# A change to a kernel

A Trainium2 kernel in raw Bass. Each change is traced through the code before it is run; then its result is given, and at the end why.

## The inputs

From the reference program:

~~~python
kernel_name = 'mk_conv_preact_d4_conv_nhwc768_r4_5d7ad4'
~~~

The reference program's inputs, by name, type and shape:

~~~text
x: float32 [8, 32, 32, 192]
L0_conv_w_qkv: float32 [192, 576]
L0_conv_b_qkv: float32 [576]
L0_conv_w_proj: float32 [192, 192]
L0_conv_b_proj: float32 [192]
L0_conv_rel_pos_h: float32 [63, 16]
L0_conv_rel_pos_w: float32 [63, 16]
L1_conv_registers: float32 [16, 192]
L1_conv_qkv_w: float32 [576, 192]
L1_conv_qkv_b: float32 [576]
L1_conv_out_w: float32 [192, 192]
L1_conv_out_b: float32 [192]
L2_conv_qkv_w: float32 [576, 192]
L2_conv_qkv_b: float32 [576]
L2_conv_proj_w: float32 [192, 192]
L2_conv_proj_b: float32 [192]
L2_conv_rel_pos_h: float32 [63, 16]
L2_conv_rel_pos_w: float32 [63, 16]
L3_conv_sin: float32 [32, 32, 16]
L3_conv_cos: float32 [32, 32, 16]
L3_conv_mask: float32 [12, 1024, 1024]
L3_conv_wq: float32 [192, 192]
L3_conv_bq: float32 [192]
L3_conv_wk: float32 [192, 192]
L3_conv_bk: float32 [192]
L3_conv_wv: float32 [192, 192]
L3_conv_bv: float32 [192]
L3_conv_lepe_w: float32 [5, 5, 1, 192]
L3_conv_lepe_b: float32 [192]
L3_conv_wo: float32 [192, 192]
L3_conv_bo: float32 [192]
~~~

## The kernel

This version passes the check below. Parts that the changes do not touch are left out, as marked.

~~~python
from contextlib import ExitStack
import numpy as np
import concourse.bass as bass
from concourse import mybir
ALU = mybir.AluOpType
ACT = mybir.ActivationFunctionType
AX = mybir.AxisListType
F32, BF16 = mybir.dt.float32, mybir.dt.bfloat16
P = 128
IMAGES, SIDE, CHANNELS, HEADS = 8, 32, 192, 12
TOKENS = SIDE * SIDE
DIM = CHANNELS // HEADS
GROUPS = 3
G = HEADS // GROUPS
HALF = CHANNELS // 2
CHUNKS = TOKENS // P
TILES = CHUNKS * G
Q = 32
BANK = 512
SCALE = float(DIM) ** -0.5
# ... lines 21 to 28 left out
def alone(eng):
    eng.nop(nofuse=True)
def need(eng, sem, value, solo=False):
    if isinstance(value, int) and value <= 0:
        return
    eng.wait_ge(sem, value)
    if solo:
        alone(eng)
def images(eng, body):
    body(0, 0, False)
    body(1, 1, False)
    with eng.Fori(1, IMAGES // 2 - 1) as p:
        body(2 * p, 0, False)
        body(2 * p + 1, 1, False)
    body(IMAGES - 2, 0, False)
    body(IMAGES - 1, 1, True)
def normalise_block(nc, sems, name, x_in, xn_out, stream_out, bias, gavg, lepe=None):
    with ExitStack() as ctx:
        def sb(n, shape):
            return ctx.enter_context(nc.sbuf_tensor(f"{name}_{n}", shape, F32))
        def sem(n):
            return sems.enter_context(nc.semaphore(f"{name}_{n}"))
        X2 = sb("x", [HALF, 2, 2, TOKENS])
        XN2 = sb("xn", [HALF, 2, 2, TOKENS])
        ST2 = sb("stream", [HALF, 2, 2, TOKENS])
# ... lines 54 to 78 left out
            wv_sb = sb("wv", [HALF, 2, CHANNELS])
            bv_sb = sb("bv", [HALF, 2])
            lw_sb = sb("lw", [HALF, 2, TAPS * TAPS])
            lb_sb = sb("lb", [HALF, 2])
            wo_sb = sb("wo", [HALF, 2, CHANNELS])
# ... lines 84 to 93 left out
        block = ctx.enter_context(nc.Block())
# ... lines 95 to 207 left out
        def _(act):
            act.wait_ge(loaded_c, 16 * consts)
            if lepe:
                act.wait_ge(pad_set, 1)
            def image(b, slot, last):
                X, ST = X2[:, slot], ST2[:, slot]
                act.wait_ge(loaded_x, 16 * b + 16)
                alone(act)
                need(act, stored_st, 16 * (b - 1), solo=True)
                nc.scalar.activation(ST[:, 0, :], X[:, 0, :], ACT.Identity, bias=bias_sb[:, 0:1])
                nc.scalar.activation(ST[:, 1, :], X[:, 1, :], ACT.Identity, bias=bias_sb[:, 1:2]).then_inc(st_ready, 1)
                if lepe:
                    act.wait_ge(v_ready, b + 1)
                    for m in range(2):
                        nc.scalar.activation(VP[:, m, 2:2 + SIDE, 2:2 + SIDE],
                                             ps_v[0:HALF, 2 * m:2 * m + 2, :].rearrange("p a (y x) -> p (a y) x", x=SIDE),
                                             ACT.Identity, bias=bv_sb[:, m:m + 1]).then_inc(v_padded, 1)
            images(act, image)
        @block.gpsimd
        def _(pool):
            nc.gpsimd.memset(power[:], -0.5).then_inc(powered, 1)
            pool.wait_ge(powered, 1)
            with pool.Fori(0, IMAGES) as b:
                pool.wait_ge(power_set, b + 1)
                nc.gpsimd.tensor_tensor(rstd[:], var[:], power[:], ALU.pow).then_inc(powered, 1)
def attend_block(nc, sems, name, kind, xn, stream, w, ident):
    rel, window, rotary = kind == "rel", kind == "window", kind == "rotary"
# ... lines 235 to 237 left out
    SLOTS = 4 if window else 2
    PROBS = 2 if rotary else 4
    PTSLOTS = 5 if rotary else 8
    UNITS = GROUPS * IMAGES
    YS = 1 if rotary else 2
    LAG = 0 if rotary else 1
    WIDTHS = [BANK, BANK] + ([P] if window else [])
    PIECES = len(WIDTHS)
    STARTS = [BANK * i for i in range(PIECES)]
    with ExitStack() as ctx:
        def sb(n, shape, dt=F32):
            return ctx.enter_context(nc.sbuf_tensor(f"{name}_{n}", shape, dt))
        def sem(n):
            return sems.enter_context(nc.semaphore(f"{name}_{n}"))
        S = ctx.enter_context(nc.psum_tensor(f"{name}_S", [P, SLOTS, KEYS], F32))
        PT = ctx.enter_context(nc.psum_tensor(f"{name}_PT", [P, 2, BANK], F32))
        O = ctx.enter_context(nc.psum_tensor(f"{name}_O", [P, BANK], F32))
        M = ctx.enter_context(nc.psum_tensor(f"{name}_M", [P, BANK], F32))
        ident_sb = sb("ident", [P, P])
        wo_sb = sb("wo", [P, CHANNELS])
        wv_sb = sb("wv", [HALF, 2, G * DIM])
        bv_sb = sb("bv", [G * DIM, 1])
        XTOK = BANK if rotary else KTOK
        X = sb("X", [HALF, 2, XTOK])
        PTS = sb("PTS", [P, PTSLOTS, KEYS])
        OSB = sb("OSB", [P, BANK])
        Y = sb("Y", [HALF, YS, BANK])
        VT = OSB[0:G * DIM, :] if rotary else sb("VT", [G * DIM, BANK])[:]
        V = sb("V", [P, 2, VC, G, DIM])
        PROB = sb("PROB", [P, PROBS, KEYS])
        nmax = sb("nmax", [P, 4])
        sums = sb("sums", [P, TILES])
        inverse = sb("inverse", [P, TILES // 2])
        KK = sb("KK", [P if rel else DIM * len(PAIRS), 2, G, KTOK], BF16)
        if rel:
# ... lines 273 to 275 left out
            QC = sb("QC", [DIM, G, TOKENS])
            RHW = sb("RHW", [2 * Q, G, TOKENS])
            RP = sb("RP", [2 * Q, PARTS, G, TOKENS], BF16)
            tab_h = sb("tab_h", [DIM, 2 * SIDE - 1])
            tab_w = sb("tab_w", [DIM, 2 * SIDE - 1])
        else:
            QQ = sb("QQ", [DIM * len(PAIRS), G, TOKENS], BF16)
        whole = sb("whole", [P, BANK])
        inverse_wide = (whole if rotary else sb("inverse_wide", [P, BANK]))[:].rearrange("p (t x) -> p t x", x=Q)
# ... lines 285 to 299 left out
        NW = len(weights)
# ... lines 301 to 308 left out
        consts_loaded = sem("consts_loaded")
        loaded = sem("loaded")
# ... lines 311 to 322 left out
        SPLIT_STEPS, REL_STEPS = 4, 3 * G if rel else 0
        UNIT_STEPS = SPLIT_STEPS * PIECES + REL_STEPS
# ... lines 325 to 328 left out
        s_ready = sem("s_ready")
        max_done = sem("max_done")
        exp_done = sem("exp_done")
        turned = sem("turned")
        evac_dve, evac_act = sem("evac_dve"), sem("evac_act")
        pv_done = sem("pv_done")
        o_out = sem("o_out")
        wo_loaded = sem("wo_loaded")
        y_stored = [sem(f"y_stored{s}") for s in range(YS)]
# ... lines 338 to 340 left out
        LOADS = NW + (3 if rotary else 1)
# ... lines 342 to 355 left out
        jobs = []
        def job(step, pe, dve=(), act=()):
            jobs.append((step, pe, list(dve), list(act)))
        def project(w_sb, rows, half):
            def run(n, par):
                cols = slice(STARTS[half], STARTS[half] + WIDTHS[half])
                if rotary:
                    cols = slice(0, BANK)
                    if half == 1:
                        nc.tensor.wait_ge(loaded_more, 16 * 3 * (n + 1))
                        alone(nc.tensor)
                for k in range(2):
                    last = nc.tensor.matmul(M[0:rows, 0:cols.stop - cols.start], w_sb[:, k, :], X[:, k, cols],
                                            start=k == 0, stop=k == 1)
                return last
            return run
# ... lines 372 to 401 left out
                    lambda par: nc.vector.tensor_scalar(whole[:], M[:], weights["bqk"][:, 0:1], None, ALU.add)])
# ... lines 403 to 462 left out
        TAIL_AT = {22: (0, 0), 24: (0, 1), 26: (0, 2)}
        TAIL_AFTER = {3: (1, 0), 4: (1, 1), 6: (1, 2)}
# ... lines 465 to 472 left out
        block = ctx.enter_context(nc.Block())
# ... lines 474 to 596 left out
            def unit(hg, b):
                n = hg * IMAGES + b + 2
                store_outputs(hg, b, 0)
                if rel:
                    split_pieces(n)
                    store_outputs(hg, b, 1)
                    split_relative(n)
                else:
                    store_outputs(hg, b, 1)
                    split_pieces(n)
# ... lines 607 to 629 left out
        def _(pe):
            def scores(u, par, tiles):
# ... lines 632 to 651 left out
                for one in todo:
                    for out_, q_, k_, *ends in one:
                        start, stop = ends or (True, True)
                        last = nc.tensor.matmul(out_, q_, k_, start=start, stop=stop)
                    last.then_inc(s_ready, 1)
            def turn(u, t):
                T = TILES * u + t
                pe.wait_ge(exp_done, T + 1)
                for h in range(TURNS):
# ... lines 661 to 666 left out
                    for j in range(4):
                        k = BANK * h + P * j
                        last = nc.tensor.transpose(PT[:, bank, P * j:P * j + P], PROB[:, t % PROBS, k:k + P], ident_sb[:])
                    last.then_inc(turned, 1)
            def output(u, par, c):
# ... lines 672 to 679 left out
                for i, (vj, j) in enumerate(blocks):
                    for g in range(G):
                        last = nc.tensor.matmul(O[Q * g:Q * g + DIM, P * (c % 4):P * (c % 4) + P], V[:, par, vj, g, :],
# ... lines 683 to 692 left out
            def tail(n, half, which, before):
                before()
                if which == 0:
                    pe.wait_ge(tail_dve, 4 * n + 2 * half + 1)
                    alone(pe)
                    for cc in range(4):
                        last = nc.tensor.matmul(M[:, P * cc:P * cc + P],
                                                inverse_wide[:, G * cc:G * cc + G, :].rearrange("p g x -> p (g x)"),
                                                ident_sb[:], start=True, stop=True)
                else:
# ... lines 703 to 707 left out
                    last = nc.tensor.matmul(M[0:HALF, :], wo_sb[:, m * HALF:(m + 1) * HALF],
                                            OSB[:], start=True, stop=True)
                last.then_inc(tail_ready, 1)
            def prologue():
                pe.wait_ge(consts_loaded, 16 * len(const))
                pe.wait_ge(w_scaled, PREPARED)
                for j in range(NJ):
                    prep(0, 0, j, (lambda j=j: prep_out(pe, 0, j - 1)) if j else (lambda: None))
            def body(u, par, first, last):
# ... lines 717 to 728 left out
                for t in range(TILES):
# ... lines 730 to 739 left out
                    if t in TAIL_AFTER and not first:
                        half, which = TAIL_AFTER[t]
# ... lines 742 to 747 left out
                    if t in TAIL_AT:
                        half, which = TAIL_AT[t]
                        tail(u, half, which, before)
                        before = lambda half=half, which=which: tail_out(pe, u, half, which)
            def epilogue():
                n = UNITS - 1
                output(n, 1, CHUNKS - 1)
                before = lambda: tail_out(pe, n, 0, 2)
                for half, which in TAIL_AFTER.values():
                    tail(n, half, which, before)
                    before = lambda half=half, which=which: tail_out(pe, n, half, which)
            pairs(pe, prologue, body, epilogue)
        @block.vector
        def _(eng):
            def scale_k(n):
                eng.wait_ge(loaded, 16 * LOADS * (n + 1))
                for ap in scaled:
                    last = nc.vector.tensor_scalar(ap, ap, SCALE, None, ALU.mult)
                last.then_inc(w_scaled, 1)
            def prep(n, par, j):
# ... lines 768 to 770 left out
                done = sum(count_dve[:j])
                for f in jobs[j][2]:
                    if f == "wait":
                        eng.wait_ge(prep_dve, PD * n + done)
# ... lines 775 to 780 left out
            def invert(n, half, split_before=0):
# ... lines 782 to 784 left out
                nc.vector.reciprocal(inverse[:], sums[:, 16 * half:16 * half + 16]).then_inc(inverted, 1)
# ... lines 786 to 788 left out
            def tail(n, half, which):
                if which:
                    return
                eng.wait_ge(o_out, 2 * n + half + 1)
                eng.wait_ge(tail_ready, 6 * n + 3 * half + 1)
                nc.vector.tensor_tensor(OSB[:], M[:], OSB[:], ALU.mult).then_inc(tail_dve, 1)
            def row_max(u, t):
                c, g = divmod(t, G)
                T = TILES * u + t
                eng.wait_ge(s_ready, T + 1)
                if rel:
                    nc.vector.tensor_reduce(nmax[:, t % 4:t % 4 + 1], S[:, t % SLOTS, :], AX.X, ALU.max,
                                            negate=True).then_inc(max_done, 1)
                    return
                need(eng, turned, TURNS * (T - PROBS + 1))
                if window:
                    add = mask_sb[:, 0 if c == 0 else 2 if c == CHUNKS - 1 else 1, :]
                else:
                    add = mask_sb[:, g, c, :]
                    if g == 0 and c % (CHUNKS // 2) == 0:
                        eng.wait_ge(mask_loaded[c // (CHUNKS // 2)], MASKS * (u + 1))
# ... lines 810 to 813 left out
            def evacuate(u, par, t):
# ... lines 815 to 817 left out
                eng.wait_ge(turned, TURNS * (TILES * u + t) + 1)
                if g == 0 or (rotary and g == 1):
                    pts_free(eng, u, par, t)
                nc.vector.tensor_copy(PTS[:, pts_slot(par, t), 0:BANK], PT[:, 0, :]).then_inc(evac_dve, 1)
            def prologue():
                nc.vector.memset(O[:], 0.0).then_inc(w_scaled, 1)
                eng.wait_ge(consts_loaded, 16 * len(const))
                if rel:
                    nc.vector.tensor_copy(KREL[:], PROB[:, 1, :]).then_inc(w_scaled, 1)
                    for p in range(2):
                        for g in range(G):
                            nc.vector.tensor_copy(KK[96:P, p, g, :], PROB[96:P, 0, :]).then_inc(w_scaled, 1)
                scale_k(0)
                for j in range(NJ):
                    prep(0, 0, j)
            def body(u, par, first, last):
# ... lines 834 to 854 left out
            def epilogue():
                n = UNITS - 1
                invert(n, 1)
                tail(n, 1, 0)
            pairs(eng, prologue, body, epilogue)
        @block.scalar
        def _(act):
# ... lines 862 to 867 left out
            def tail(n, half, which):
                if not which:
                    return
                k = 2 * half + which - 1
                act.wait_ge(tail_ready, 6 * n + 3 * half + which + 1)
                need(act, y_stored[k % YS], 16 * (4 // YS * n + k // YS))
                nc.scalar.copy(Y[:, k % YS, :], M[0:HALF, :]).then_inc(tail_act, 1)
            def exponential(u, t):
                T = TILES * u + t
                act.wait_ge(max_done, T + 1)
                if rel:
                    need(act, turned, TURNS * (T - PROBS + 1))
                src = S[:, t % SLOTS, :] if rel else PROB[:, t % PROBS, :]
                nc.scalar.activation(PROB[:, t % PROBS, :], src, ACT.Exp, bias=nmax[:, t % 4:t % 4 + 1],
                                     scale=1.0 if rel else -1.0, accum_out=sums[:, t:t + 1]).then_inc(exp_done, 1)
            def evacuate(u, par, t):
# ... lines 884 to 886 left out
                act.wait_ge(turned, TURNS * (TILES * u + t + 1))
# ... lines 888 to 890 left out
                nc.scalar.copy(PTS[:, pts_slot(par, t), k0:k0 + BANK], PT[:, 1, :]).then_inc(evac_act, 1)
            def outputs(u, half):
                act.wait_ge(pv_done, CHUNKS * u + 4 * half + 4)
                nc.scalar.copy(OSB[:], O[:]).then_inc(o_out, 1)
            def prologue():
                for j in range(NJ):
                    prep(0, 0, j)
            def body(u, par, first, last):
                exponential(u, 0)
                for t in range(TILES):
                    if t + 1 < TILES:
                        exponential(u, t + 1)
                    if t == 2 and not first:
                        outputs(u - 1, 1)
                    if t - 1 in TAIL_AFTER and not first:
                        tail(u - 1, *TAIL_AFTER[t - 1])
                    if t - 1 in job_at and not last:
                        prep(u + 1, 1 - par, job_at[t - 1])
                    if t - 1 in TAIL_AT:
                        tail(u, *TAIL_AT[t - 1])
                    if t == (20 if rotary else 18):
                        outputs(u, 0)
                    evacuate(u, par, t)
            def epilogue():
                n = UNITS - 1
                outputs(n, 1)
# ... lines 917 to 922 stand in the diff
    xn = scratch("xn_scratch")
    streams = [scratch(f"stream{i}") for i in range(3)] + [out]
    x = a["x"]
    sems = ExitStack()
    for i, kind in enumerate(("rel", "window", "rel", "rotary")):
        pre = f"L{i}_"
# ... lines 929 to 935 stand in the diff
    return w.reshape(2, HALF, -1).transpose(1, 0, 2)
def _by_group(w):
    return _halves(w).reshape(HALF, 2, GROUPS, G * DIM).transpose(2, 0, 1, 3)
def _spread_heads(w):
    z = np.zeros(w.shape[:-1] + (G, Q), w.dtype)
    z[..., 0:DIM] = w.reshape(w.shape[:-1] + (G, DIM))
    return z.reshape(w.shape[:-1] + (P,))
def _turn_pairs(w):
    return w.reshape(w.shape[:-1] + (-1, 2))[..., ::-1].reshape(w.shape)
def _layouts(inp):
    f = np.float32
    a = {}
    a["x"] = inp["x"].reshape(IMAGES, TOKENS, 2, HALF).transpose(0, 3, 2, 1)
    a["ident"] = np.eye(P, dtype=f)
# ... lines 950 to 955 left out
    wo = {0: inp["L0_conv_w_proj"], 1: inp["L1_conv_out_w"].T, 2: inp["L2_conv_proj_w"].T, 3: inp["L3_conv_wo"].T}
    bo = {0: inp["L0_conv_b_proj"], 1: inp["L1_conv_out_b"], 2: inp["L2_conv_proj_b"], 3: inp["L3_conv_bo"]}
    for i in range(4):
        if i == 3:
            (wq, wk, wv), (bq, bk, bv) = qkv[3], bias[3]
        else:
            wq, wk, wv = (qkv[i][:, n * CHANNELS:(n + 1) * CHANNELS] for n in range(3))
            bq, bk, bv = (bias[i][n * CHANNELS:(n + 1) * CHANNELS] for n in range(3))
        def by(b):
            return b.reshape(GROUPS, G * DIM)
        p = f"L{i}_"
        a[p + "wv"], a[p + "bv"] = _by_group(wv), by(bv)[:, :, None]
        a[p + "wo"] = _spread_heads(wo[i].T.reshape(CHANNELS, GROUPS, G * DIM).transpose(1, 0, 2)).transpose(0, 2, 1)
        a[p + "bo"] = bo[i].reshape(2, HALF).T
        if i in (0, 2):
            a[p + "wqk"] = np.concatenate([_by_group(wq), _by_group(wk)], axis=-1)
# ... lines 972 to 983 stand in the diff
                    a[p + "w" + n] = np.concatenate([_by_group(turned(wq)), _by_group(turned(wk))], axis=-1)
                    a[p + "b" + n] = np.concatenate([by(turned(bq)), by(turned(bk))], axis=-1)[:, :, None]
        if i == 1:
            regs = np.zeros((CHANNELS, P), f)
            regs[:, 0:REGS] = inp["L1_conv_registers"].T
            a[p + "regs"] = _halves(regs)
            mask = np.full((P, 3, KEYS_W), -1e30, f)
            for n, c, k0 in ((0, 0, 0), (1, 1, 0), (2, CHUNKS - 1, CHUNKS - 3)):
                q, k = P * c + np.arange(P), P * k0 + np.arange(3 * P)
                ok = np.ones((P, 3 * P), bool)
                for qi, ki in ((q // SIDE, k // SIDE), (q % SIDE, k % SIDE)):
                    start = np.clip(qi - WINDOW // 2, 0, SIDE - WINDOW)[:, None]
                    ok &= (ki[None, :] >= start) & (ki[None, :] < start + WINDOW)
                mask[:, n, 0:3 * P][ok] = 0
# ... lines 998 to 1020 left out
~~~

## The check

Each version is built for the chip and then run in the instruction-level simulator with its race detector on. The run must end, and the outputs must be finite and agree with the reference within bounds. A version can fail by a data race, a semaphore race, a deadlock, NaN or inf, wrong values, a read of memory that it has not written, or a refusal by the build. The simulator fills memory that was never written with NaN and refuses most reads of bytes that still belong to an earlier tile.

## Change 1, to the kernel above

~~~diff
--- before.py
+++ after.py
@@ -917,6 +917,561 @@
                 tail(n, 1, 1)
                 tail(n, 1, 2)
             pairs(act, prologue, body, epilogue)
+def attend_rel(nc, sems, name, xn, stream, w, ident):
+    UNITS = GROUPS * IMAGES
+    STEPS = 2 * CHUNKS
+    RING, PRING = 3, 4
+    AHEAD = 12
+    JOBS = {1: ("sel1", "qk0"), 2: ("inv1", "qk1"), 3: ("v",), 4: ("nm1", "wo10"), 5: ("wo11",), 6: ("rel0",),
+            8: ("rel1",), 9: ("sel0", "rel2"), 10: ("rel3",), 11: ("inv0",), 12: ("nm0", "wo00"), 13: ("wo01",)}
+    ORDER = [n for s in range(STEPS) for n in
+             [("st", s, pr, sd) for pr in range(2) for sd in range(2)] + list(JOBS.get(s, ()))]
+    AT = {n: i for i, n in enumerate(ORDER)}
+    BY_DVE = ("sel0", "sel1", "inv0", "inv1", "qk0", "qk1", "v")
+    TAIL1 = {"sel1", "inv1", "wo10", "wo11"}
+    MADE = {"qk0", "qk1", "rel0", "rel1", "rel2", "rel3"}
+    SKIP = {0: TAIL1, UNITS - 2: MADE, UNITS - 1: MADE | {"v", "nm0"}, UNITS: set(ORDER) - TAIL1}
+    START = [("qk0", 0), ("qk1", 0)] + [(f"rel{r}", 0) for r in range(4)] + [("qk0", 1), ("qk1", 1), ("v", 0)] + [
+        (f"rel{r}", 1) for r in range(4)] + [("nm0", 0)]
+    assert len(ORDER) % RING == 0
+    def kind(n):
+        return "dve" if n in BY_DVE else "act"
+    def tally(names, k):
+        return sum(k in ("pe", kind(n)) for n in names)
+    def used(u):
+        skip = SKIP.get(u, ()) if isinstance(u, int) else ()
+        return [n for n in ORDER if n not in skip]
+    def base(u, k):
+        started = tally([n for n, _ in START], k)
+        if isinstance(u, int) and u == 0:
+            return started
+        if isinstance(u, int) and u >= UNITS - 1:
+            return base(u - 1, k) + tally(used(u - 1), k)
+        return tally(ORDER, k) * u + started - tally(TAIL1, k)
+    def upto(u, n, k):
+        mine = used(u)
+        return base(u, k) + tally(mine[:mine.index(n) + 1], k)
+    def begun(n, v, k):
+        return tally([m for m, _ in START[:START.index((n, v)) + 1]], k)
+    def slot(n):
+        return AT[n] % RING
+    with ExitStack() as ctx:
+        def sb(n, shape):
+            return ctx.enter_context(nc.sbuf_tensor(f"{name}_{n}", shape, F32))
+        def sem(n):
+            return sems.enter_context(nc.semaphore(f"{name}_{n}"))
+        S = ctx.enter_context(nc.psum_tensor(f"{name}_S", [P, 2, 2, BANK], F32))
+        T = ctx.enter_context(nc.psum_tensor(f"{name}_T", [P, RING, BANK], F32))
+        O = ctx.enter_context(nc.psum_tensor(f"{name}_O", [P, BANK], F32))
+        QX = sb("QX", [P, 2, 2, 2, TOKENS])
+        KX = sb("KX", [P, 2, 2, TOKENS])
+        PROB = sb("PROB", [P, PRING, G, BANK])
+        V = sb("V", [P, 2, CHUNKS, G, 2 * DIM])
+        X = sb("X", [HALF, 2, 2, TOKENS])
+        whole = sb("whole", [P, 2, TOKENS])
+        QC = sb("QC", [DIM, G, TOKENS])
+        RL = sb("RL", [P, 4, BANK])
+        RF = sb("RF", [P, G, BANK])
+        OSB = sb("OSB", [P, BANK])
+        Y = sb("Y", [HALF, 2, BANK])
+        nmp = sb("nmp", [P, 2, 4, G, 2])
+        nm = sb("nm", [P, 2, 4, G])
+        MR = sb("MR", [G, 2, BANK])
+        inverse = sb("inverse", [P, 4 * G])
+        inverse_wide = sb("inverse_wide", [P, BANK])
+        ident_sb = sb("ident", [P, P])
+        tab_h = sb("tab_h", [DIM, 2 * SIDE - 1])
+        tab_w = sb("tab_w", [DIM, SIDE, SIDE])
+        tab_d = sb("tab_d", [DIM, SIDE, SIDE])
+        factor = sb("factor", [P, 1])
+        wqk_sb = sb("wqk", [HALF, 2, 2, P])
+        bqk_sb = sb("bqk", [P, 2, 1])
+        wv_sb = sb("wv", [HALF, 2, 2, G * DIM])
+        bv_sb = sb("bv", [P, 2, G * DIM])
+        wo_sb = sb("wo", [P, CHANNELS])
+        consts_loaded = sem("consts_loaded")
+        set_up = sem("set_up")
+        loaded = sem("loaded")
+        qc_moved = sem("qc_moved")
+        k_moved = sem("k_moved")
+        rows_moved = [sem(f"rows{h}_moved") for h in range(2)]
+        nm_moved = sem("nm_moved")
+        t_ready = sem("t_ready")
+        t_dve, t_act = sem("t_dve"), sem("t_act")
+        s_ready, s_done = sem("s_ready"), sem("s_done")
+        nm_ready = sem("nm_ready")
+        pv_done = sem("pv_done")
+        o_out = sem("o_out")
+        permuted = sem("permuted")
+        widened = sem("widened")
+        wo_loaded = sem("wo_loaded")
+        y_stored = [sem(f"y{s}_stored") for s in range(2)]
+        out_of = {"act": t_act, "dve": t_dve}
+        LOADS, ROWS = 16 * 5, 16 * 10
+        CONSTS = 16 * 5
+        SETUP = 3
+        def images(eng, body):
+            for hg in range(GROUPS):
+                first = 4 if hg == 0 else 0
+                for b in range(first):
+                    body(hg, b, b % 2)
+                with eng.Fori(first // 2, IMAGES // 2) as p:
+                    for par in range(2):
+                        body(hg, 2 * p + par, par)
+        block = ctx.enter_context(nc.Block())
+        @block.sync
+        def _(sp):
+            sp.dma_start(ident_sb[:], ident).then_inc(consts_loaded, 16)
+            sp.dma_start(tab_h[:], w["tab_h"]).then_inc(consts_loaded, 16)
+            sp.dma_start(tab_w[:], w["tab_w"]).then_inc(consts_loaded, 16)
+            for sd in range(2):
+                sp.dma_start(KX[64 * sd:64 * sd + 64].rearrange("p a b t -> p (a b) t"),
+                             w["ones"].unsqueeze(1).to_broadcast([64, 4, TOKENS])).then_inc(consts_loaded, 16)
+            def load(hg, b, par):
+                sp.dma_start(X[:, par], xn[b]).then_inc(loaded, 16)
+                sp.dma_start(wqk_sb[:, par], w["wqk"][hg]).then_inc(loaded, 16)
+                sp.dma_start(bqk_sb[:, par], w["bqk"][hg]).then_inc(loaded, 16)
+                sp.dma_start(wv_sb[:, par], w["wv"][hg]).then_inc(loaded, 16)
+                sp.dma_start(bv_sb[:, par], w["bvb"][hg]).then_inc(loaded, 16)
+            def lines(v, par, ready):
+                sp.wait_ge(t_dve, ready)
+                alone(sp)
+                for g in range(G):
+                    sp.dma_start(QC[:, g], whole[DIM * g:DIM * g + DIM, par]).then_inc(qc_moved, 16)
+            def maxima(u, par, qh, ready):
+                sp.wait_ge(t_act, ready)
+                alone(sp)
+                for g in range(G):
+                    row, cols = 64 * (g % 2) + 63, slice(qh * BANK, (qh + 1) * BANK)
+                    sp.dma_start(QX[row:row + 1, par, g // 2, :, cols],
+                                 MR[g:g + 1, qh].unsqueeze(1).to_broadcast([1, 2, BANK])).then_inc(nm_moved, 16)
+            def rows(v, par, half):
+                cols = slice(half * BANK, (half + 1) * BANK)
+                for sd in range(2):
+                    for j in range(2):
+                        sp.dma_start(QX[64 * sd:64 * sd + 16, par, :, j, cols],
+                                     RF[64 * half + 16 * j:64 * half + 16 * j + 16, sd:G:2]).then_inc(rows_moved[half], 16)
+                    for pr in range(2):
+                        sp.dma_start(QX[64 * sd + 32:64 * sd + 64, par, pr, :, cols],
+                                     RF[64 * half + 32:64 * half + 64, 2 * pr + sd].unsqueeze(1).to_broadcast([32, 2, BANK])
+                                     ).then_inc(rows_moved[half], 16)
+                    for pr in range(2):
+                        g = 2 * pr + sd
+                        sp.dma_start(QX[64 * sd + 16:64 * sd + 32, par, pr, :, cols],
+                                     whole[DIM * g:DIM * g + DIM, par, cols].unsqueeze(1).to_broadcast([DIM, 2, BANK])
+                                     ).then_inc(rows_moved[half], 16)
+            def keys(v, par):
+                for g in range(G):
+                    at = 64 * (g % 2) + 16
+                    sp.dma_start(KX[at:at + DIM, par, g // 2], whole[64 + DIM * g:64 + DIM * g + DIM, par]
+                                 ).then_inc(k_moved, 16)
+            def section(n, par, bring):
+                v, u = n - 1, n - 3
+                fixed = isinstance(n, int)
+                made, early, turned = not fixed or n <= UNITS, fixed and n <= 2, not fixed or 2 < n < UNITS + 2
+                if made:
+                    lines(v, 1 - par, begun("qk1", v, "dve") if early else upto(u, "qk1", "dve"))
+                if not early:
+                    maxima(u, 1 - par, 1, upto(u, "nm1", "act"))
+                if bring:
+                    if early:
+                        need(sp, t_ready, begun("v", 0, "pe") if n == 2 else 0)
+                    else:
+                        sp.wait_ge(t_ready, upto(u, "v", "pe"))
+                    alone(sp)
+                    bring()
+                if early and n == 2:
+                    maxima(0, 0, 0, begun("nm0", 0, "act"))
+                elif turned:
+                    maxima(n - 2, par, 0, upto(u, "nm0", "act"))
+                if made:
+                    sp.wait_ge(permuted, 16 * (v + 1))
+                    if not early:
+                        sp.wait_ge(t_ready, upto(u, ("st", CHUNKS - 1, 1, 1), "pe"))
+                    alone(sp)
+                    rows(v, 1 - par, 0)
+                    if not early:
+                        sp.wait_ge(t_ready, upto(u, ("st", STEPS - 1, 1, 1), "pe"))
+                        alone(sp)
+                    keys(v, 1 - par)
+                    rows(v, 1 - par, 1)
+            def image(hg, b, par):
+                n = hg * IMAGES + b
+                if isinstance(n, int) and n == 0:
+                    load(0, 0, 0)
+                else:
+                    section(n, par, lambda: load(hg, b, par))
+            images(sp, image)
+            for n in range(UNITS, UNITS + 3):
+                section(n, n % 2, None)
+        @block.gpsimd
+        def _(pool):
+            def permute(v, r, ready):
+                pool.wait_ge(t_act, ready)
+                if r == 0:
+                    for half in range(2):
+                        need(pool, rows_moved[half], ROWS * v)
+                alone(pool)
+                for quad in range(4):
+                    lines = slice(32 * quad, 32 * quad + 32)
+                    if quad % 2 == 0:
+                        src = RL[lines, r].rearrange("p (i g x) -> p i g x", g=G, x=SIDE)
+                        dst = RF[lines].rearrange("p g (i x) -> p i g x", x=SIDE)[:, 4 * r:4 * r + 4]
+                    else:
+                        src = RL[lines, r].rearrange("p (x g y) -> p x g y", g=G, y=16)
+                        dst = RF[lines].rearrange("p g (y x) -> p x g y", x=SIDE)[:, 8 * r:8 * r + 8]
+                    nc.gpsimd.tensor_copy(dst, src).then_inc(permuted, 1)
+            def widen(ready):
+                pool.wait_ge(t_dve, ready)
+                alone(pool)
+                nc.gpsimd.tensor_copy(inverse_wide[:].rearrange("p (t x) -> p t x", x=Q),
+                                      inverse[:].unsqueeze(2).to_broadcast([P, 4 * G, Q])).then_inc(widened, 1)
+            def store(b, half, ready):
+                for m in range(2):
+                    pool.wait_ge(t_act, ready[m])
+                    alone(pool)
+                    pool.dma_start(stream[b][:, m, half * BANK:(half + 1) * BANK], Y[:, m],
+                                   accum_op=ALU.add).then_inc(y_stored[m], 16)
+            def unit(hg, b, more):
+                u = hg * IMAGES + b
+                need(pool, t_ready, upto(u, "wo11", "pe") if not isinstance(u, int) or u else 0, solo=True)
+                pool.dma_start(wo_sb[:], w["wo"][hg]).then_inc(wo_loaded, 16)
+                if more:
+                    for r in range(2):
+                        permute(u + 2, r, upto(u, f"rel{r}", "act"))
+                widen(upto(u, "sel0", "dve"))
+                if more:
+                    for r in range(2, 4):
+                        permute(u + 2, r, upto(u, f"rel{r}", "act"))
+                store(b, 0, [upto(u, f"wo0{m}", "act") for m in range(2)])
+                widen(upto(u + 1, "sel1", "dve"))
+                store(b, 1, [upto(u + 1, f"wo1{m}", "act") for m in range(2)])
+            for v in range(2):
+                for r in range(4):
+                    permute(v, r, begun(f"rel{r}", v, "act"))
+            for hg in range(GROUPS):
+                last = hg == GROUPS - 1
+                if hg == 0:
+                    unit(0, 0, True)
+                with pool.Fori(int(hg == 0), IMAGES - 2 if last else IMAGES) as b:
+                    unit(hg, b, True)
+                if last:
+                    for b in range(IMAGES - 2, IMAGES):
+                        unit(hg, b, False)
+            for done in y_stored:
+                pool.wait_ge(done, 16 * 2 * UNITS)
+        def bodies(eng, prologue, body, epilogue):
+            prologue()
+            body(0, 0)
+            body(1, 1)
+            with eng.Fori(1, UNITS // 2 - 1) as p:
+                body(2 * p, 0)
+                body(2 * p + 1, 1)
+            body(UNITS - 2, 0)
+            body(UNITS - 1, 1)
+            epilogue()
+        def is_last(u):
+            return isinstance(u, int) and u == UNITS - 1
+        def maxed(u, par, s):
+            if s < STEPS - AHEAD:
+                return u, par, s + AHEAD
+            return u + 1, 1 - par, s - (STEPS - AHEAD)
+        @block.tensor
+        def _(pe):
+            def free(u, *names):
+                waits = {}
+                for n in names:
+                    mine = used(u)
+                    i = AT[n] - RING
+                    while i >= 0 and ORDER[i] not in mine:
+                        i -= RING
+                    if i >= 0:
+                        k = kind(ORDER[i])
+                        waits[k] = upto(u, ORDER[i], k)
+                    elif isinstance(u, int) and u == 0:
+                        for k in ("act", "dve"):
+                            waits.setdefault(k, base(0, k))
+                    else:
+                        back = used(u - 1)
+                        i += len(ORDER)
+                        while ORDER[i] not in back:
+                            i -= RING
+                        k = kind(ORDER[i])
+                        if k not in waits:
+                            waits[k] = upto(u - 1, ORDER[i], k)
+                        else:
+                            waits[k] = upto(u - 1, ORDER[i], k)
+                for k, value in waits.items():
+                    pe.wait_ge(out_of[k], value)
+            def transposed(u, par, s, pr):
+                qh, kc = divmod(s, CHUNKS)
+                free(u, ("st", s, pr, 0), ("st", s, pr, 1))
+                if pr == 0 and kc == 0:
+                    pe.wait_ge(nm_moved, 64 * (2 * u + qh + 1))
+                alone(pe)
+                for sd in range(2):
+                    lines = slice(64 * sd, 64 * sd + 64)
+                    nc.tensor.matmul(T[:, slot(("st", s, pr, sd))], KX[lines, par, pr, P * kc:P * kc + P],
+                                     QX[lines, par, pr, kc // 4, qh * BANK:(qh + 1) * BANK],
+                                     start=True, stop=True).then_inc(t_ready, 1)
+            def straight(w_, par, m, pr):
+                c, kh = divmod(m, 2)
+                need(pe, s_done, 32 * w_ + 2 * m + pr - 1)
+                if pr == 0 and m == 0:
+                    pe.wait_ge(k_moved, 64 * (w_ + 1))
+                if pr == 0 and m % 8 == 0:
+                    pe.wait_ge(rows_moved[m // 8], ROWS * (w_ + 1))
+                alone(pe)
+                for sd in range(2):
+                    lines = slice(64 * sd, 64 * sd + 64)
+                    nc.tensor.matmul(S[:, pr, sd], QX[lines, par, pr, kh, P * c:P * c + P],
+                                     KX[lines, par, pr, kh * BANK:(kh + 1) * BANK],
+                                     start=True, stop=True).then_inc(s_ready, 1)
+            def values(u, par, s):
+                qh, kc = divmod(s, CHUNKS)
+                pe.wait_ge(t_act, upto(u, ("st", s, 1, 1), "act"))
+                if kc == 0:
+                    need(pe, o_out, 2 * u + qh)
+                alone(pe)
+                for g in range(G):
+                    last = nc.tensor.matmul(O[Q * g:Q * g + Q], V[:, par, kc, g], PROB[:, s % PRING, g],
+                                            start=kc == 0, stop=kc == CHUNKS - 1)
+                last.then_inc(pv_done, 1)
+            def project(v, par, half, to):
+                pe.wait_ge(loaded, LOADS * (v + 1))
+                alone(pe)
+                for k in range(2):
+                    last = nc.tensor.matmul(T[:, to], wqk_sb[:, par, k], X[:, par, k, half * BANK:(half + 1) * BANK],
+                                            start=k == 0, stop=k == 1)
+                last.then_inc(t_ready, 1)
+            def project_v(par, to):
+                alone(pe)
+                for kc in range(CHUNKS):
+                    for k in range(2):
+                        last = nc.tensor.matmul(T[:, to, 64 * kc:64 * kc + 64], X[:, par, k, P * kc:P * kc + P],
+                                                wv_sb[:, par, k], start=k == 0, stop=k == 1)
+                last.then_inc(t_ready, 1)
+            def relative(v, r, to):
+                pe.wait_ge(qc_moved, 64 * (v + 1))
+                alone(pe)
+                for a in range(8):
+                    for half in range(2):
+                        x = 8 * r + a
+                        at = 64 * half
+                        last = nc.tensor.matmul(T[at + 32:at + 64, to, 64 * a:64 * a + 64], tab_d[:, x],
+                                                QC[:, :, half * BANK + x:(half + 1) * BANK:SIDE], start=True, stop=True)
+                        if a < 4:
+                            i = 16 * half + 4 * r + a
+                            nc.tensor.matmul(T[at:at + 32, to, P * a:P * a + P],
+                                             tab_h[:, SIDE - 1 - i:2 * SIDE - 1 - i],
+                                             QC[:, :, SIDE * i:SIDE * i + SIDE], start=True, stop=True)
+                last.then_inc(t_ready, 1)
+            def turn_max(u, qh, to):
+                pe.wait_ge(nm_ready, 2 * u + qh + 1)
+                alone(pe)
+                for c in range(4):
+                    last = nc.tensor.matmul(T[0:G, to, P * c:P * c + P], nm[:, qh, c], ident_sb[:], start=True, stop=True)
+                last.then_inc(t_ready, 1)
+            def tail(u, half, which, to, ready):
+                if which == "sel":
+                    pe.wait_ge(o_out, 2 * u + half + 1)
+                    alone(pe)
+                    for c in range(4):
+                        last = nc.tensor.matmul(T[:, to, G * c:G * c + G], OSB[:, P * c:P * c + P],
+                                                ident_sb[:, DIM:P:Q], start=True, stop=True)
+                elif which == "inv":
+                    pe.wait_ge(widened, 2 * u + half + 1)
+                    alone(pe)
+                    for c in range(4):
+                        last = nc.tensor.matmul(T[:, to, P * c:P * c + P], inverse_wide[:, P * c:P * c + P], ident_sb[:],
+                                                start=True, stop=True)
+                else:
+                    m = int(which[2])
+                    if m == 0:
+                        pe.wait_ge(t_dve, ready)
+                        pe.wait_ge(wo_loaded, 16 * (u + 1))
+                    alone(pe)
+                    last = nc.tensor.matmul(T[0:HALF, to], wo_sb[:, m * HALF:(m + 1) * HALF], OSB[:], start=True, stop=True)
+                last.then_inc(t_ready, 1)
+            def job(u, par, n):
+                if n not in used(u):
+                    return
+                free(u, n)
+                to = slot(n)
+                if n[:2] == "qk":
+                    project(u + 2, par, int(n[2]), to)
+                elif n == "v":
+                    project_v(1 - par, to)
+                elif n[:3] == "rel":
+                    relative(u + 2, int(n[3]), to)
+                elif n == "nm1":
+                    turn_max(u, 1, to)
+                elif n == "nm0":
+                    turn_max(u + 1, 0, to)
+                else:
+                    half = int(n[-2] if n[:2] == "wo" else n[-1])
+                    which = "wo" + n[-1] if n[:2] == "wo" else n[:3]
+                    tail(u - half, half, which, to, upto(u, f"inv{half}", "dve") if which == "wo0" else None)
+            def prologue():
+                pe.wait_ge(consts_loaded, CONSTS)
+                pe.wait_ge(set_up, SETUP)
+                alone(pe)
+                for i, (n, v) in enumerate(START):
+                    to = (i + 1) % RING
+                    if i >= RING:
+                        back = START[i - RING]
+                        pe.wait_ge(out_of[kind(back[0])], begun(*back, kind(back[0])))
+                    if n == "nm0":
+                        for m in range(8):
+                            for pr in range(2):
+                                straight(0, 0, m, pr)
+                        turn_max(0, 0, to)
+                    elif n == "v":
+                        project_v(0, to)
+                    elif n[:2] == "qk":
+                        project(v, v, int(n[2]), to)
+                    else:
+                        relative(v, int(n[3]), to)
+                for m in range(8, AHEAD):
+                    for pr in range(2):
+                        straight(0, 0, m, pr)
+            def body(u, par):
+                for s in range(STEPS):
+                    w_, wpar, m = maxed(u, par, s)
+                    for pr in range(2):
+                        transposed(u, par, s, pr)
+                        if not (is_last(u) and s >= STEPS - AHEAD):
+                            straight(w_, wpar, m, pr)
+                    if s:
+                        values(u, par, s - 1)
+                    elif not isinstance(u, int) or u:
+                        values(u - 1, 1 - par, STEPS - 1)
+                    for n in JOBS.get(s, ()):
+                        job(u, par, n)
+            def epilogue():
+                values(UNITS - 1, 1, STEPS - 1)
+                for n in ("sel1", "inv1", "wo10", "wo11"):
+                    job(UNITS, 0, n)
+            bodies(pe, prologue, body, epilogue)
+        @block.vector
+        def _(eng):
+            def row_max(w_, m, pr):
+                c, kh = divmod(m, 2)
+                qh, c = divmod(c, 4)
+                eng.wait_ge(s_ready, 64 * w_ + 4 * m + 2 * pr + 2)
+                nc.vector.tensor_reduce(nmp[:, qh, c, 2 * pr:2 * pr + 2, kh], S[:, pr], AX.X, ALU.max).then_inc(s_done, 1)
+            def combine(w_, qh):
+                eng.wait_ge(s_done, 32 * w_ + 16 * (qh + 1))
+                nc.vector.tensor_reduce(nm[:, qh], nmp[:, qh], AX.X, ALU.max, negate=True).then_inc(nm_ready, 1)
+            def take(n, to, ready, v, par, tail):
+                eng.wait_ge(t_ready, ready)
+                if n[:2] == "qk":
+                    half = int(n[2])
+                    alone(eng)
+                    ins = nc.vector.tensor_scalar(whole[:, par, half * BANK:(half + 1) * BANK], T[:, to],
+                                                  bqk_sb[:, par, 0:1], factor[:, 0:1], ALU.add, ALU.mult)
+                elif n == "v":
+                    need(eng, pv_done, STEPS * (v - 1))
+                    alone(eng)
+                    ins = nc.vector.tensor_tensor(
+                        V[:, par, :, :, 0:DIM], T[:, to].rearrange("p (c g d) -> p c g d", g=G, d=DIM),
+                        bv_sb[:, par].rearrange("p (g d) -> p g d", d=DIM).unsqueeze(1).to_broadcast([P, CHUNKS, G, DIM]),
+                        ALU.add)
+                elif n[:3] == "sel":
+                    need(eng, widened, tail, solo=True)
+                    ins = nc.vector.reciprocal(inverse[:], T[:, to, 0:4 * G])
+                else:
+                    alone(eng)
+                    ins = nc.vector.tensor_tensor(OSB[:], T[:, to], OSB[:], ALU.mult)
+                ins.then_inc(t_dve, 1)
+            def prologue():
+                nc.vector.memset(factor[0:64], 1.0)
+                nc.vector.memset(factor[64:P], SCALE).then_inc(set_up, 1)
+                nc.vector.memset(V[:, :, :, :, DIM:2 * DIM], 1.0).then_inc(set_up, 1)
+                eng.wait_ge(consts_loaded, CONSTS)
+                nc.vector.tensor_tensor(tab_d[:], tab_w[:], tab_w[:, :, SIDE - 1:SIDE].to_broadcast([DIM, SIDE, SIDE]),
+                                        ALU.subtract).then_inc(set_up, 1)
+                eng.wait_ge(set_up, SETUP)
+                alone(eng)
+                for i, (n, v) in enumerate(START):
+                    if n == "nm0":
+                        for m in range(8):
+                            for pr in range(2):
+                                row_max(0, m, pr)
+                        combine(0, 0)
+                    elif kind(n) == "dve":
+                        take(n, (i + 1) % RING, begun(n, v, "pe"), v, v, 0)
+                for m in range(8, AHEAD):
+                    for pr in range(2):
+                        row_max(0, m, pr)
+            def jobs(u, par, names):
+                for n in names:
+                    if n in used(u) and kind(n) == "dve":
+                        tail = 2 * u + (0 if n[-1] == "0" else -1)
+                        v, vpar = (u + 1, 1 - par) if n == "v" else (u + 2, par)
+                        take(n, slot(n), upto(u, n, "pe"), v, vpar, tail)
+            def body(u, par):
+                for s in range(STEPS):
+                    w_, _, m = maxed(u, par, s)
+                    if not (is_last(u) and s >= STEPS - AHEAD):
+                        for pr in range(2):
+                            row_max(w_, m, pr)
+                        if m % 8 == 7:
+                            combine(w_, m // 8)
+                    jobs(u, par, JOBS.get(s, ()))
+            def epilogue():
+                jobs(UNITS, 0, ("sel1", "inv1"))
+            bodies(eng, prologue, body, epilogue)
+        @block.scalar
+        def _(act):
+            def exponential(u, s, pr, sd):
+                act.wait_ge(t_ready, upto(u, ("st", s, pr, sd), "pe"))
+                if pr == 0 and sd == 0:
+                    need(act, pv_done, STEPS * u + s - PRING + 1, solo=True)
+                nc.scalar.activation(PROB[:, s % PRING, 2 * pr + sd], T[:, slot(("st", s, pr, sd))], ACT.Exp
+                                     ).then_inc(t_act, 1)
+            def outputs(u, half):
+                act.wait_ge(pv_done, STEPS * u + CHUNKS * (half + 1))
+                if half:
+                    act.wait_ge(t_ready, upto(u, "wo01", "pe"))
+                elif not isinstance(u, int) or u:
+                    act.wait_ge(t_ready, upto(u, "wo11", "pe"))
+                alone(act)
+                nc.scalar.copy(OSB[:], O[:]).then_inc(o_out, 1)
+            def take(n, to, ready, v, stores):
+                act.wait_ge(t_ready, ready)
+                if n[:3] == "rel":
+                    need(act, permuted, 16 * v, solo=True)
+                    ins = nc.scalar.copy(RL[:, int(n[3])], T[:, to])
+                elif n[:2] == "nm":
+                    ins = nc.scalar.copy(MR[:, int(n[2])], T[0:G, to])
+                else:
+                    m = int(n[3])
+                    need(act, y_stored[m], 16 * stores, solo=True)
+                    ins = nc.scalar.copy(Y[:, m], T[0:HALF, to])
+                ins.then_inc(t_act, 1)
+            def prologue():
+                for i, (n, v) in enumerate(START):
+                    if kind(n) == "act":
+                        take(n, (i + 1) % RING, begun(n, v, "pe"), v, 0)
+            def jobs(u, names):
+                for n in names:
+                    if n in used(u) and kind(n) == "act":
+                        take(n, slot(n), upto(u, n, "pe"), u + 2, 2 * u - (n[:3] == "wo1"))
+            def body(u, par):
+                for s in range(STEPS):
+                    for pr in range(2):
+                        for sd in range(2):
+                            exponential(u, s, pr, sd)
+                    if s == 0 and (not isinstance(u, int) or u):
+                        outputs(u - 1, 1)
+                    if s == CHUNKS:
+                        outputs(u, 0)
+                    jobs(u, JOBS.get(s, ()))
+            def epilogue():
+                outputs(UNITS - 1, 1)
+                jobs(UNITS, ("wo10", "wo11"))
+            bodies(act, prologue, body, epilogue)
 def program(nc, a, out):
     def scratch(n):
         return nc.dram_tensor(n, (IMAGES, HALF, 2, TOKENS), F32).ap()
@@ -929,7 +1484,10 @@
         w = {n[3:]: ap for n, ap in a.items() if n.startswith(pre)}
         lepe = {"wv": w["wv_all"], "bv": w["bv_all"], "lw": w["lw"], "lb": w["lb"], "wo": w["wo_all"]} if i == 3 else None
         normalise_block(nc, sems, f"n{i}", x, xn, streams[i], w["bo"], a["gavg"], lepe)
-        attend_block(nc, sems, f"a{i}", kind, xn, streams[i], w, a["ident"])
+        if kind == "rel":
+            attend_rel(nc, sems, f"a{i}", xn, streams[i], w, a["ident"])
+        else:
+            attend_block(nc, sems, f"a{i}", kind, xn, streams[i], w, a["ident"])
         x = streams[i]
     sems.close()
 def _halves(w):
@@ -972,12 +1530,13 @@
             a[p + "bqk"] = np.concatenate([by(bq), by(bk)], axis=-1)[:, :, None]
             rh = inp[f"L{i}_conv_rel_pos_h"][::-1].T
             rw = inp[f"L{i}_conv_rel_pos_w"][::-1].T
-            a[p + "tab_h"], a[p + "tab_w"] = rh, rw
+            a[p + "tab_h"] = rh
+            a[p + "tab_w"] = np.stack([rw[:, SIDE - 1 - x:2 * SIDE - 1 - x] for x in range(SIDE)], axis=1)
+            a[p + "bvb"] = np.broadcast_to(by(bv)[:, None, :], (GROUPS, P, G * DIM))
             key, line = np.arange(TOKENS)[None, :], np.arange(Q)[:, None]
-            by_row, by_col = (key // SIDE == line).astype(f), (key % SIDE == line).astype(f)
-            a[p + "ones"] = np.concatenate([np.zeros((96, TOKENS), f),
-                                            (key // SIDE % DIM == line % DIM).astype(f)])
-            a[p + "ones_rel"] = np.concatenate([by_col, by_col, by_col, by_row])
+            a[p + "ones"] = np.concatenate([(key // SIDE % DIM == line[0:DIM]).astype(f), np.zeros((DIM, TOKENS), f),
+                                            (key % SIDE == line).astype(f)])
+            a[p + "ones"][63] = 1.0
         else:
             for n, turned in (("qk", lambda t: t), ("qkr", _turn_pairs)):
                 if n == "qk" or i == 3:
~~~

### Trace

1. Hunks in order.
 - Hunk 1 adds `attend_rel`. PSUM is `S`, `T`, `O`. SBUF is `QX` to `wo_sb`. Semaphores run from `consts_loaded` to `y_stored`. SP does loads and row moves, Pool permutes, widens and stores, and PE, DVE and ACT share the `T` ring of 3.
 - Hunk 2 sends kind "rel" (layers 0 and 2) to `attend_rel`.
 - Hunk 3 reshapes `tab_w`, adds `bvb`, makes `ones` 64 rows with row 63 equal to 1, and drops `ones_rel`.

2. Space. PSUM: `S` takes 2*2 banks, `T` 3 and `O` 1, which is 8 of 8. SBUF in bytes per partition: QX 32768, KX 16384, PROB 32768, V 8192, X 16384, whole 8192, QC 16384, RL 8192, RF 8192, and the rest about 26000. The total is near 174 KB, far below 208 KiB.

3. Ring order. 16 steps of 4 "st" entries give 64, and `JOBS` holds 2+2+1+2+1+1+1+2+1+1+2+1 = 17. 81 % 3 = 0, so the assert holds. PE issues both `transposed` calls, then `values`, then jobs. ACT issues four exponentials, then jobs, and DVE issues its jobs in order. All three follow `ORDER`. Is a slot overwritten early in `free`? For u = 0 with i < 0 it waits for `base(0, k)` on both engines, which is every prologue take. Otherwise it waits for the last used entry of the same slot. When two names map to one engine, the later one overwrites with the larger count. This closes.

4. Row tiles. `transposed` and `straight` put sd 0 at partitions 0-63 and sd 1 at 64-127, two row tiles. The Trainium skill's PSUM page says that row tiles must not write one bank together. `S[:, pr, sd]` and consecutive `slot` values are different banks, so it holds for the two matmuls of one call.

5. `relative`. At r = 3, a = 3, half = 1, i = 31 and the `tab_h` slice is 0:32. At i = 0 it is 31:63, inside 63 columns. Row tables write P*a for a < 4, which is 512 columns. Column tables write 64*a for a < 8, also 512. Each is a complete single-matmul group, so a later clear of the written-bits loses nothing. `last` at a = 7, half = 1 is the last matmul issued. The Pool view of `(x g y)` is 8*4*16 = 512. Shapes close.

6. The -max row. `straight` multiplies QX row 63 by KX row 63, which is 1. Is row 63 zero then? `tab_d` subtracts key column 31, so line 31 of quads 1 and 3 is exactly zero, and this lands in QX row 63. The subtraction is a per-query constant and leaves softmax unchanged. `maxima` later writes -max there, after `combine` and `turn_max`. This closes.

7. `nm_moved`. Four DMAs add 64, and PE waits for `64 * (2*u + qh + 1)`. Could the next batch fill the count? `maxima(u+1, …, 0)` waits for nm0 at step 12, while PE passed the wait for (u, 1) at step 8 before issuing nm0. `maxima(u, …, 1)` follows nm1 at step 4, after the step 0 wait. No mixing.

8. Batch constants against issues.
 - Consts: ident, tab_h, tab_w and two `ones` are 5, and `CONSTS = 16 * 5`.
 - `load`: X, wqk, bqk, wv and bv are 5, and `LOADS` is 16*5.
 - `lines`: 4 DMAs, and PE waits 64.
 - `keys`: 4 DMAs, and PE waits 64.
 - `permute`: 4 quads by 4 r is 16, and SP waits `16 * (v + 1)`.
 - `set_up`: 3 increments, and `SETUP` is 3.

9. `rows(v, par, half)` by hand. For sd = 0, `for j in range(2)` issues 2 DMAs, each covering both pr through `:`. The first `for pr in range(2)` issues 2 for lines 32:64. The second issues 2 for lines 16:32 from `whole`. That is 6 per sd and 12 in all, each `.then_inc(rows_moved[half], 16)`, giving 192. The constant is `ROWS = 16 * 10` = 160. Are two of the DMAs perhaps on another semaphore? All three statements name `rows_moved[half]`, so the count differs by 32.

10. First meeting. In the prologue, `straight(0, 0, 0, 0)` runs `pe.wait_ge(rows_moved[0], ROWS * 1)`, which is 160. Twelve DMAs are issued back to back with no wait among them. Any mix of their increments can bring 160 while up to two whole DMAs, or parts of several, are unlanded. The Trainium skill's DMA page states that completion is not first-in first-out per issuing engine and that an intermediate value does not tell which bytes have landed. The matmul after the wait reads `QX[lines, 0, pr, kh, …]`, which those DMAs write. In issue order the last two write lines 80:96 of pr 0 and pr 1.

11. Does another wait cover the missing 32? The other wait of the first `straight` is `k_moved >= 64`. SP issues `keys` after `rows(v, …, 0)`, and SP never waits on `rows_moved`. For w = 0 no wait on `rows_moved` closes it.

12. Later trips. At w = 1 the threshold is 320 against 384 issued, so 192 come from w = 0 and 128 from w = 1, which is 8 of 12. At w = 2 it is 480 against 576, or 6 of 12. At w = 5 it is 960 against 1152, equal to the full count of the five earlier batches, so the wait demands nothing of its own batch. Pool's `need(pool, rows_moved[half], ROWS * v)` at v = 1 is 160 too.

13. Remaining places.
 - `y_stored` gets one increment per (unit, half) for each m, and the final wait is 16*2*UNITS, which agrees.
 - `widened` rises twice per unit, and PE waits for 2u+half+1.
 - `V`'s sum columns are memset to 1 before `set_up`.
 - No wait is too high, so no hang is expected.

14. Forecast. The certain fault is the 160 threshold over 12 unordered increments of 16. It appears first at PE's first `rows_moved[0]` wait, before the dependent matmul reads. A wait that different increments can meet is a semaphore race. The overlap on `QX` is the data race behind it, and unwritten reads or wrong values could follow. The wait itself is met first.

Verdict before the run: it fails with a semaphore race (chance of passing: 4 in 100).

### Result

The version failed with a data race.

~~~text
RaceCondition: Single-core race (core 0)
WRITE(a0_bv) without proper synchronization with prior op READ(a0_bv) which is DVE instruction #121, but this WRITE is only synchronized with DVE instructions through #120. The current op is SDMA packets on HWDGE queue of SP (qSPDynamicHW) engines 0,1,2,3,4,5,6,7,8,9,10,11,12,13,14,15 (#81 on engine 0).
Prior Instruction I-5581 : DVE TensorTensor out=[dt.float32@a0_V_set:[[2048, 128], [32, 32], [1, 16]]] in=[dt.float32@a0_T_set:[[1536, 128], [1, 512]], dt.float32@a0_bv_set:[[128, 128], [0, 8], [1, 64]]] op=AluOpType.add  update:S[a0_t_dve]++1
Current Instruction I-571 :  SP DMACopy out=[dt.float32@a0_bv_set:[[128, 128], [1, 64]]] in=[dt.float32@L0_bvb_set:[[64, 128], [1, 64]]] queue=qSPDynamicHW mode=Copy oob_is_err=True cce_op=AluOpType.bypass single_packet=False ant_dge_precooked=True  update:S[a0_loaded]+=16
~~~

## Trying a fix

The message, printed whole, pairs DVE #121, the TensorTensor with `ALU.add` reading `a0_bv`, with SP's I-571, the `bvb` load. SP is ordered only behind DVE #120. `section` gates `bring()` on `t_ready` for job "v": PE has projected, but `take` reads `bv_sb` afterwards and then raises `t_dve`. At n = 2 the reused half can be overwritten early; that wait sets it off. The two waits before `bring()` should count "v" on `t_dve`, which also covers PE's reads of `X` and both weights.

Two more waits are short. As step 9 counted, `rows` issues 12 DMAs against `ROWS` of 10. In `free`, unit 0 skips `sel1`: for ("st", 2, 0, 0) and its partner the predecessors are entries 7 and, after the skip, 5, both ACT. The later assignment replaces the larger count. Step 3's claim fails there. The greatest position per engine must win.

~~~diff
--- before.py
+++ after.py
@@ -1008,5 +1008,5 @@
         y_stored = [sem(f"y{s}_stored") for s in range(2)]
         out_of = {"act": t_act, "dve": t_dve}
-        LOADS, ROWS = 16 * 5, 16 * 10
+        LOADS, ROWS = 16 * 5, 16 * 12
         CONSTS = 16 * 5
         SETUP = 3
@@ -1076,7 +1076,7 @@
                 if bring:
                     if early:
-                        need(sp, t_ready, begun("v", 0, "pe") if n == 2 else 0)
+                        need(sp, t_dve, begun("v", 0, "dve") if n == 2 else 0)
                     else:
-                        sp.wait_ge(t_ready, upto(u, "v", "pe"))
+                        sp.wait_ge(t_dve, upto(u, "v", "dve"))
                     alone(sp)
                     bring()
@@ -1180,5 +1180,5 @@
         def _(pe):
             def free(u, *names):
-                waits = {}
+                waits, places = {}, {}
                 for n in names:
                     mine = used(u)
@@ -1188,5 +1188,7 @@
                     if i >= 0:
                         k = kind(ORDER[i])
-                        waits[k] = upto(u, ORDER[i], k)
+                        if k not in places or i > places[k]:
+                            places[k] = i
+                            waits[k] = upto(u, ORDER[i], k)
                     elif isinstance(u, int) and u == 0:
                         for k in ("act", "dve"):
@@ -1198,7 +1200,6 @@
                             i -= RING
                         k = kind(ORDER[i])
-                        if k not in waits:
-                            waits[k] = upto(u - 1, ORDER[i], k)
-                        else:
+                        if k not in places or i - len(ORDER) > places[k]:
+                            places[k] = i - len(ORDER)
                             waits[k] = upto(u - 1, ORDER[i], k)
                 for k, value in waits.items():
~~~

Each load now follows DVE's last read of the half it replaces, and DVE's "v" depends on no load still withheld, so no cycle arises. `ROWS` becomes 192, exactly the 12 increments of 16 issued, so neither PE nor Pool can hang on it. `free` can only wait for a later, already issued job. No space is added. The remaining risk is a further ordering fault or wrong values that the early stop hid in the large new block. Chance of passing: 77 in 100.

The patched version failed with a data race.

~~~text
RaceCondition: Serialization hazard (Pool instruction with Q7 core 0 reading SBUF partitions 32-47 then Pool instruction with Q7 core 2 reading SBUF partitions 32-47): the earlier instruction is Pool instruction #60 and engine Pool is only synchronized with Pool instructions through #53 when the current instruction issues; two Q7 cores both reading, or both writing, the same 16 SBUF partitions at the same time can corrupt data and hang the Pool engine (seen on trn2 hardware). Make the Pool engine wait for the earlier instruction's completion before it issues the current one.
Earlier instruction:
I-1344 :  PL TensorCopy out=[dt.float32@a0_RF_set+65544:[[2048, 32], [1, 8], [32, 64]]] in=[dt.float32@a0_RL_set+66048:[[2048, 32], [1, 512]]]  update:S[a0_permuted]++1
Current instruction:
[cut]
~~~

### A second try, on top of the first

The first fault is gone: `a0_bv` is not reported again, and the run now stops on another one that the early stop hid. The message is cut before the current instruction. The earlier one, Pool #60, reads `RL` at offset 66048 = 32 * 2048 + 512, so it is `permute` with quad 1 and r = 1. Starting at partition 32, core 0 reads 32-47. Pool is synchronized only through #53. Four-quad copies put only cores 0 and 1 on any lines, never crosswise; the other Pool copy, `widen`, starts at 0 over `P` lines, so its core 2 has 32-47. In `unit` it follows r = 1 with a wait on `t_dve` only. The reverse order, `widen` before r = 2 or before the next unit's r = 0, is equally open, and so is the second `widen` after r = 3. Each change of kind needs Pool's own completion count.

~~~diff
--- before.py
+++ after.py
@@ -1107,6 +1107,7 @@
         @block.gpsimd
         def _(pool):
-            def permute(v, r, ready):
+            def permute(v, r, ready, wide=0):
                 pool.wait_ge(t_act, ready)
+                need(pool, widened, wide)
                 if r == 0:
                     for half in range(2):
@@ -1122,6 +1123,7 @@
                         dst = RF[lines].rearrange("p g (y x) -> p x g y", x=SIDE)[:, 8 * r:8 * r + 8]
                     nc.gpsimd.tensor_copy(dst, src).then_inc(permuted, 1)
-            def widen(ready):
+            def widen(ready, copied):
                 pool.wait_ge(t_dve, ready)
+                pool.wait_ge(permuted, copied)
                 alone(pool)
                 nc.gpsimd.tensor_copy(inverse_wide[:].rearrange("p (t x) -> p t x", x=Q),
@@ -1139,11 +1141,11 @@
                 if more:
                     for r in range(2):
-                        permute(u + 2, r, upto(u, f"rel{r}", "act"))
-                widen(upto(u, "sel0", "dve"))
+                        permute(u + 2, r, upto(u, f"rel{r}", "act"), 2 * u)
+                widen(upto(u, "sel0", "dve"), 16 * (u + 2) + 8 if more else 16 * UNITS)
                 if more:
                     for r in range(2, 4):
-                        permute(u + 2, r, upto(u, f"rel{r}", "act"))
+                        permute(u + 2, r, upto(u, f"rel{r}", "act"), 2 * u + 1)
                 store(b, 0, [upto(u, f"wo0{m}", "act") for m in range(2)])
-                widen(upto(u + 1, "sel1", "dve"))
+                widen(upto(u + 1, "sel1", "dve"), 16 * (u + 3) if more else 16 * UNITS)
                 store(b, 1, [upto(u + 1, f"wo1{m}", "act") for m in range(2)])
             for v in range(2):
~~~

Before the first `widen` of unit u, Pool has issued 16 * (u + 2) + 8 copies, before the second 16 * (u + 3), and 16 * UNITS once `more` is false. `widened` stands at 2 * u when a unit begins and at 2 * u + 1 before r = 2. Every wait counts work already issued by Pool, so none can hang, and both directions of the hazard close. A further hidden fault in later units or in layer 2 remains possible. Chance of passing: 80 in 100.

The patched version passed the check.

The run confirms that the patched version passes, in the simulator only (it was not run on a chip). The patch cures both reported races. It gives up some overlap of the loads with DVE and of Pool's copies with each other. No run tested the `ROWS` or `free` hunks alone. In the second try, "before the next unit's r = 0, is equally open" is false: `upto(u, "wo11", "pe")` comes after PE's wait for `widened` at 2 * u, so that added wait is redundant.

## Why change 1 failed

A buffer may be reloaded only after its last reader has finished, and `t_ready` for "v" is what lets DVE begin reading, so it cannot show that DVE has ended. The lines are new with the change, so no earlier order protected them.

The code settles that a chip has no order either. For images 0 and 2 the rewritten bytes are the same, since hg is 0 for both.

The second fault has another rule. Pool's cores are counted from the start partition of the operand, and the Trainium skill's GPSIMD page states that consecutive Pool instructions are no barrier between cores. The message is cut before its current instruction; that this is `widen` is read from the code, whose only other Pool copies in `attend_rel` use cores 0 and 1 alone.

The trace in hindsight. No step visited the load's reuse of `bv_sb`. Step 8 counted `load` as 5 DMAs and never asked who last reads each of the five buffers. No step compared the start partitions of Pool's `permute` and `widen` copies either.

Step 14 puts the `ROWS` wait first. `START` places ("v", 0) before ("nm0", 0), where `straight` first waits on `rows_moved`. The 12-against-10 count is right, so `ROWS` was too small by the code; no run reported it. As step 12 counts, the wait at w = 5 asks nothing of its own batch. The forecast that this wait is met first was wrong, and so was the verdict of a semaphore race.

Step 3 is false where it says "the later one overwrites with the larger count". Among the predecessors for ("st", 2, 0, 1) at position 11 is "sel1" at 8, which u = 0 skips, so the smaller ACT count of entry 5 replaced that of entry 7. The patched version keeps the latest position per engine in `free`; no run reported this fault either.

To carry over. When a reload of several double-buffered inputs is released by one semaphore, list the last reader of every buffer by engine; a matmul's completion does not cover the Vector add that reads the bias afterwards. On Pool, also compare the start partitions of successive instructions, since a different start gives the same partitions to another core.
